# A change to a kernel

A Trainium2 kernel in raw Bass. Each change is traced through the code before it is run; then its result is given, and at the end why.

## The inputs

From the reference program:

~~~python
kernel_name = 'mk_prb_d1_jaxref_r8_d39e0a'
_drawn_inputs = setup_inputs
def setup_inputs(seed: int=0):
    np.random.seed(seed)
    _w = jnp.asarray
    def _L0_attn_setup():
        import jax, jax.numpy as jnp
        import numpy as np
        NUM_BUCKETS = 63
        def _rp_bucket(N):
            rel = jnp.arange(N)[None, :] - jnp.arange(N)[:, None]
            half = NUM_BUCKETS // 2
            return (jnp.clip(rel, -half, half) + half).astype(jnp.int32)
        key = jax.random.key(seed)
        ks = jax.random.split(key, 7)
        B, N, C, H = (4, 128, 128, 16)
        hd = C // H
        g = lambda k, shp, sc: jax.random.normal(k, shp, jnp.float32) * sc
        return {'x': g(ks[0], (B, N, C), 1.0), 'w_qkv': g(ks[1], (3 * C, C), C ** (-0.5)), 'w_proj': g(ks[2], (C, C), C ** (-0.5)), 'b_proj': jnp.zeros((C,), jnp.float32), 'rpe_q_table': g(ks[3], (H, hd, NUM_BUCKETS), 0.02), 'rpe_k_table': g(ks[4], (H, hd, NUM_BUCKETS), 0.02), 'rpe_v_table': g(ks[5], (H, NUM_BUCKETS, hd), 0.02)}
    _L0_attn_in = _L0_attn_setup()
    def _L0_ffn_setup():
        import jax, jax.numpy as jnp
        import numpy as np
        E = 64
        K = 6
        CAP = 64
        ROUTE_SCALE = 1.0
        key = jax.random.key(seed)
        ks = jax.random.split(key, 9)
        B, S, D, I = (2, 128, 128, 88)
        SI = 2 * I
        s = 0.02
        return {'x': jax.random.normal(ks[0], (B, S, D), jnp.float32), 'gate_w': jax.random.normal(ks[1], (E, D), jnp.float32) * s, 'gate_b': jnp.zeros((E,), jnp.float32), 'w1': jax.random.normal(ks[2], (E, I, D), jnp.float32) * s, 'w2': jax.random.normal(ks[3], (E, D, I), jnp.float32) * s, 'w3': jax.random.normal(ks[4], (E, I, D), jnp.float32) * s, 'ws1': jax.random.normal(ks[5], (SI, D), jnp.float32) * s, 'ws2': jax.random.normal(ks[6], (D, SI), jnp.float32) * s, 'ws3': jax.random.normal(ks[7], (SI, D), jnp.float32) * s}
    _L0_ffn_in = _L0_ffn_setup()
    _d = {'L0_attn_x': _L0_attn_in['x'], 'L0_attn_w_qkv': _L0_attn_in['w_qkv'], 'L0_attn_w_proj': _L0_attn_in['w_proj'], 'L0_attn_b_proj': _L0_attn_in['b_proj'], 'L0_attn_rpe_q_table': _L0_attn_in['rpe_q_table'], 'L0_attn_rpe_k_table': _L0_attn_in['rpe_k_table'], 'L0_attn_rpe_v_table': _L0_attn_in['rpe_v_table'], 'L0_ffn_gate_w': _L0_ffn_in['gate_w'], 'L0_ffn_gate_b': _L0_ffn_in['gate_b'], 'L0_ffn_w1': _L0_ffn_in['w1'], 'L0_ffn_w2': _L0_ffn_in['w2'], 'L0_ffn_w3': _L0_ffn_in['w3'], 'L0_ffn_ws1': _L0_ffn_in['ws1'], 'L0_ffn_ws2': _L0_ffn_in['ws2'], 'L0_ffn_ws3': _L0_ffn_in['ws3']}
    _x0 = _d['L0_attn_x']
    _d['L0_attn_x'] = jax.random.normal(jax.random.fold_in(jax.random.key(seed), 1), (4, 1024, 128), dtype=_x0.dtype)
    del _x0
    return _d
def setup_inputs(seed=0):
    import zlib
    import numpy as np
    out = dict(_drawn_inputs(seed))
    spreads = {'L0_attn_b_proj': (0.0, 0.367), 'L0_ffn_gate_b': (0.0, 0.8)}
    factors = {'L0_attn_rpe_q_table': 39.96,
     'L0_attn_rpe_k_table': 64.0,
     'L0_attn_rpe_v_table': 16.493,
     'L0_ffn_gate_w': 8.0,
     'L0_ffn_w1': 8.0,
     'L0_ffn_w2': 8.0,
     'L0_ffn_w3': 8.0,
     'L0_ffn_ws1': 8.0,
     'L0_ffn_ws2': 8.0,
     'L0_ffn_ws3': 8.0}
    for name, (base, spread) in spreads.items():
        noise = np.random.default_rng([zlib.crc32(name.encode()), seed]).standard_normal(out[name].shape)
        drawn = base * np.exp(spread * noise) if base else spread * noise
        out[name] = jnp.asarray(drawn.astype(out[name].dtype))
    for name, factor in factors.items():
        out[name] = (out[name] * factor).astype(out[name].dtype)
    return out
~~~

## The kernel

This version passes the check below. Parts that the changes do not touch are left out, as marked.

~~~python
from contextlib import ExitStack
import concourse.bass as bass
from concourse import mybir
F32 = mybir.dt.float32
BF16 = mybir.dt.bfloat16
I32 = mybir.dt.int32
ALU = mybir.AluOpType
ACT = mybir.ActivationFunctionType
AX = mybir.AxisListType
P = 128
COMBOS = 6
K_PART = [0, 0, 1, 1, 0, 2]
Q_PART = [0, 1, 0, 1, 2, 0]
TILE = 32
WIN = 3 * TILE
DIST = 4 * TILE - 1
ROW_M = 64
ROW_C = 67
ROW_K = 73
ROWS = 76
# ... lines 21 to 24 left out
def wait(eng, sem, value):
    if not isinstance(value, int) or value > 0:
        eng.wait_ge(sem, value)
# ... lines 28 to 33 left out
def value_kind(variant, s):
    if variant == 0:
        return 0
    if variant == 1:
# ... lines 38 to 45 stand in the diff
    G = T // 512
    H = 16
    HD = C // H
    HEADS = B * H
    NJ = N // P
    E = gate_b.shape[1]
    I = w1.shape[2]
    SC = float(HD) ** -0.5
    TOPK, CAP = 6, 64
# ... lines 55 to 57 left out
    with ctx:
        def sb(name, shape, dt=F32):
            return ctx.enter_context(nc.sbuf_tensor(name, shape, dt))
        def sem(name):
            return ctx.enter_context(nc.semaphore(name))
        def dram(name, shape, dt=F32):
            return nc.dram_tensor(name, shape, dt, kind="Internal").ap()
        q_stack = dram("q_stack", [H * HD, COMBOS, T], BF16)
# ... lines 66 to 72 stand in the diff
        dp_d = dram("dp_d", [DIST, DROW])
        xb_d = dram("xb_d", [E * CAP, C])
        yb_d = dram("yb_d", [E * CAP, C])
# ... lines 76 to 82 stand in the diff
        Qs = sb("Qs", [ROWS, 4, N], BF16)
        Ks = sb("Ks", [ROWS, 4, 2, N], BF16)
        Ksf = Ks[:, :, :, :].rearrange("p a b c -> p (a b c)")
        Qsf = Qs[:, :, :].rearrange("p a b -> p (a b)")
        tab = sb("tab", [ROWS, 4, 2, P], BF16)
        WT = sb("WT", [P, 4, NJ, WIN])
        Vst = sb("Vst", [P, 2, NJ, 8, 9])
        dq_e = sb("dq_e", [P, N])
        dq_s = sb("dq_s", [P, N])
        aj_e = sb("aj_e", [P, NJ, P])
        pa_s = sb("pa_s", [P, NJ, P])
        dp_e = sb("dp_e", [P, N])
        dp_s = sb("dp_s", [P, N])
# ... lines 96 to 99 left out
        ident = sb("ident", [P, P])
        zcol = sb("zcol", [P, 1])
# ... lines 102 to 104 left out
        yg = sb("yg", [P, TOPK, C])
# ... lines 106 to 108 left out
        ew2 = sb("ew2", [P, 2, 2 * C])
        exb = sb("exb", [P, 2, C])
        def cut(t, at, shape, dt=F32):
            n = 1
            for s in shape[1:]:
                n *= s
            w = n if dt == F32 else n // 2
            a = t[:, at:at + w]
            if dt != F32:
                a = a.bitcast(dt)
            names = " ".join("abcd"[:len(shape) - 1])
            kw = {"abcd"[k]: shape[k + 1] for k in range(len(shape) - 1)}
            return (a.rearrange(f"p ({names}) -> p {names}", **kw) if len(shape) > 2 else a), at + w
        at = 0
        LG, at = cut(PT, at, [P, NB, E])
        RB, at = cut(PT, at, [P, NB, E])
        RC, at = cut(PT, at, [P, NB, E])
        RD, at = cut(PT, at, [P, NB, E])
        ONf = ON[:, :, :].rearrange("p a b -> p (a b)")
        at = 0
        RV66, at = cut(ONf, at, [P, NB, E + 2])
        maskb, at = cut(ONf, at, [P, NB, E], BF16)
# ... lines 131 to 153 stand in the diff
        at = 0
        HG, at = cut(WTf, at, [P, 2, 512])
        wq_s, at = cut(WTf, at, [P, 3 * C + E])
        ws1_s, at = cut(WTf, at, [P, 2 * I])
        ws3_s, at = cut(WTf, at, [P, 2 * I])
        ws2_s, at = cut(WTf, at, [P, 2, C])
        bp_s, at = cut(WTf, at, [P, C])
        cqk, at = cut(WTf, at, [P, 2, 2 * H])
        st6, at = cut(WTf, at, [P, NB, 6])
        mean, at = cut(WTf, at, [P, NB])
# ... lines 164 to 189 stand in the diff
        xt_psum, xt_ready, qk_psum, qf_ready, kf_ready = (
            sem("xt_psum"), sem("xt_ready"), sem("qk_psum"), sem("qf_ready"), sem("kf_ready"))
        vg_psum, vg_copied = sem("vg_psum"), sem("vg_copied")
        sh_psum, sh_exp, sh_ready, z_psum, z_added = (
            sem("sh_psum"), sem("sh_exp"), sem("sh_ready"), sem("z_psum"), sem("z_added"))
        c_psum, cf_ready, cqk_scaled = sem("c_psum"), sem("cf_ready"), sem("cqk_scaled")
        q_cut, k_cut, c_cut, stacks_out = sem("q_cut"), sem("k_cut"), sem("c_cut"), sem("stacks_out")
        tv_psum, tv_ready, tabs_cut, tabs_out = (
            sem("tv_psum"), sem("tv_ready"), sem("tabs_cut"), sem("tabs_out"))
        route_max, route_exp, mask_ready, pos_psum, pos_read, idx_ready, wts_ready = (
            sem("route_max"), sem("route_exp"), sem("mask_ready"), sem("pos_psum"), sem("pos_read"),
            sem("idx_ready"), sem("wts_ready"))
        stack_in = [sem(f"stack_in{r}") for r in range(4)]
        wt_in = [sem(f"wt_in{r}") for r in range(4)]
        s1_ready, s1_read, s2_ready, s2_read = (
            sem("s1_ready"), sem("s1_read"), sem("s2_ready"), sem("s2_read"))
        accT_psum, mparts_ready, mrow_psum, mrow_ready = (
            sem("accT_psum"), sem("mparts_ready"), sem("mrow_psum"), sem("mrow_ready"))
        dq_psum, dq_copied, dq_out, dq_in = sem("dq_psum"), sem("dq_copied"), sem("dq_out"), sem("dq_in")
        aj_psum, aj_copied, aj_out = sem("aj_psum"), sem("aj_copied"), sem("aj_out")
        pa_out = [sem("pa_out0"), sem("pa_out1")]
        pa_in = sem("pa_in")
# ... lines 212 to 223 left out
        def iterations(eng, body):
# ... lines 225 to 229 left out
            yield
            with eng.Fori(HALF_LOOPS, LOOPS) as i:
                for r in range(4):
# ... lines 233 to 250 stand in the diff
            sp.dma_start(bp_s, b_proj.partition_broadcast(P)).then_inc(w_in, 16)
            sp.dma_start(gb_s, gate_b.partition_broadcast(P)).then_inc(w_in, 16)
# ... lines 253 to 264 stand in the diff
            sp.dma_start(dp_d[:, N:DROW], Z[0:DIST, 0:P]).then_inc(zeros_out, 16)
            sp.dma_start(pa_d.rearrange("(a p) n -> p a n", p=P), Z[:, :].rearrange("p (a n) -> p a n", n=P)).then_inc(zeros_out, 16)
            for n in range(E * CAP // 1024):
                sp.dma_start(xb_d[n * 1024:(n + 1) * 1024, :].rearrange("(p a) n -> p (a n)", p=P),
                             Z[:, :]).then_inc(zeros_out, 16)
            Zb = Z[0:H, :].bitcast(BF16)
# ... lines 271 to 298 stand in the diff
            def load_stacks(i, c):
                h, r = (4 * i + c) % HEADS, c % 4
                b, hh = batch_of(h), h % H
                tok = bass.ds(b * N, N)
                qs = q_stack.rearrange("(h d) n t -> h (d n) t", h=H)[bass.ds(hh, 1), :, tok].rearrange("a n t -> (a n) t")
                sp.dma_start(Qs[0:48, r, :], qs).then_inc(stack_in[r], 16)
                sp.dma_start(Qs[ROW_M:ROW_M + 9, r, :], q_far[bass.ds(hh, 1), :, tok].rearrange("a n t -> (a n) t")
                             ).then_inc(stack_in[r], 16)
                ks = k_stack.rearrange("(h d) n t -> h (d n) t", h=H)[bass.ds(hh, 1), :, tok].rearrange("a n t -> (a n) t")
                kf = k_far[bass.ds(hh, 1), :, tok].rearrange("a (v n) t -> n (a v) t", v=2)
                for v in range(2):
# ... lines 310 to 316 stand in the diff
            def window_out(c, i, part):
                h = 4 * i + c
                sp.wait_ge(s2_read, SLOTS * h + 8 * part + 8)
                wait(sp, pa_in, 16 * h)
                for s in range(4):
                    src = rows(PT[:, :], 0, PT[TILE * s:TILE * s + TILE, 0:1].ap)
                    base = PT[TILE * s:TILE * s + TILE, TILE * s + 4 * part * (N + P):TILE * s + 4 * part * (N + P) + WIN]
                    src = rows(base, base.offset, [list(base.ap[0]), [N + P, 4], [1, WIN]])
                    sp.dma_start(shear(s, 4 * part, 4 * part + 4, pa_d), src).then_inc(pa_out[part], 16)
# ... lines 326 to 383 left out
            sp.wait_ge(ex_out, 32 * (E // 2))
            for p in range(2):
                sp.wait_ge(ew_in[p], 64 * (E // 4 + 1))
            for _ in steps:
                pass
            sp.wait_ge(stack_in[0], 96 * (HEADS // 4 + 1))
            ov = out.rearrange("b (j p) c -> p (b j) c", p=P)
            with sp.Fori(0, G) as g:
                sp.wait_ge(pj_add, g + 1)
                sp.dma_start(ov[:, bass.ds(g * 4, 4), :], X[:, bass.ds(g * 4, 4), :]).then_inc(stored, 16)
# ... lines 394 to 461 stand in the diff
                for k in range(TOPK):
                    pool.indirect_dma_start(
                        out=xb_d, out_offset=bass.IndirectOffsetOnAxis(ap=idx[:, blk, k:k + 1], axis=0),
                        in_=XNA[:, blk, :], in_offset=None, bounds_check=E * CAP - 1, oob_is_err=False,
                    ).then_inc(scattered, 16)
            pool.wait_ge(ex_out, 32 * (E // 2))
            pool.memset(yg[:, :, :], 0.0).then_inc(y_added, 1)
            for blk in range(NB):
# ... lines 470 to 479 left out
                pool.wait_ge(gathered, 16 * TOPK * (blk + 1))
# ... lines 481 to 483 left out
                ystep(4, yg[:, 0, :], yg[:, 0, :], yg[:, 2, :], ALU.add)
                ystep(5, X[:, blk, :], X[:, blk, :], yg[:, 0, :], ALU.add)
        @block.tensor
# ... lines 487 to 529 stand in the diff
                mm(PS[:, m, :], trib, maskb[:, 8 * m:8 * m + 8, :].rearrange("p a e -> p (a e)"), stop=False)
                mm(PS[:, m, :], oneb, prevb[:, 8 * m:8 * m + 8, :].rearrange("p a e -> p (a e)"),
                   start=False).then_inc(pos_psum, 1)
# ... lines 533 to 690 left out
            with pe.Fori(0, G) as g:
# ... lines 692 to 697 left out
                for q in range(4):
                    ins = mm(PS[:, 1, q * P:(q + 1) * P], accm[:, 1, q * P:(q + 1) * P], wp[:, :], start=q == 0)
                ins.then_inc(pj_y, 1)
        @block.scalar
# ... lines 702 to 725 stand in the diff
            act.wait_ge(wts_ready, 1)
            act.wait_ge(pads_set, 1)
            def exps(i, c, u):
# ... lines 729 to 731 left out
                if half == 0:
                    wait(act, pv_done, NJ * (h - 1) + J + 1)
                    wait(act, pa_out[J // 4], 64 * h)
# ... lines 735 to 761 left out
            with act.Fori(0, E // 4) as k:
                for p in range(2):
# ... lines 764 to 767 left out
                    act.activation(dq_e[0:I, 256 + p * P:256 + p * P + P], PS[0:I, 7, 0:P], ACT.Exp, scale=-1.0).then_inc(ex_e, 1)
            for _ in steps:
                pass
            with act.Fori(0, G) as g:
                act.wait_ge(pj_T, g + 1)
                act.wait_ge(pj_y, g)
                act.activation(accm[:, 1, 0:512], PS[:, 0, :], ACT.Copy).then_inc(pj_Tc, 1)
        @block.vector
        def _(dve):
            n = [0]
            def step(ins):
# ... lines 779 to 785 stand in the diff
            for a in range(2):
                ins = dve.tensor_copy(TV[:, :, 4 * a:4 * a + 4, :].rearrange("p h v d -> p v h d"),
                                      PS[:, a, :].rearrange("p (v h d) -> p v h d", v=4, h=H))
            ins.then_inc(tv_ready, 1)
            dve.wait_ge(x_in, 64)
            with dve.Fori(0, NB) as k:
                dve.bn_stats(st6[:, bass.ds(k, 1), :].rearrange("p a s -> p (a s)"),
                             X[:, bass.ds(k, 1), :].rearrange("p a c -> p (a c)")).then_inc(bn_done, 1)
            dve.wait_ge(bn_done, NB)
# ... lines 795 to 801 left out
            step(dve.tensor_scalar(mean, mean, 0.5, None, ALU.mult))
            step(dve.tensor_scalar(rstd, rstd, 1e-5, None, ALU.add))
            dve.sem_inc(stats_ready, 1)
# ... lines 805 to 834 stand in the diff
                    src = PS[:, 3 + a, 0:384].rearrange("p (q n) -> p q n", q=2)
                    for q in range(2):
                        dve.tensor_copy(
                            VRf[:, bass.ds(g // 2, 1), bass.ds((g % 2) * 4 + 2 * a + q, 1), :, :].rearrange("p b j h d -> p (b j h) d"),
# ... lines 839 to 857 stand in the diff
            dve.wait_ge(vg_copied, G)
            step(dve.tensor_reduce(rmax, LG, AX.X, ALU.max))
            step(dve.tensor_tensor(RB, LG, over_e(rmax), ALU.subtract))
# ... lines 861 to 907 left out
            def iteration(i, c, peeled):
                h = 4 * i + c
                on = lambda m: (not peeled) or 0 <= c + m < HEADS
                for s in range(SLOTS):
                    if on(1):
                        dve.wait_ge(s1_ready, SLOTS * (h + 1) + s + 1)
                        dst = accm[:, (c + 1) % 2, 512 * (s % 2):512 * (s % 2) + 512]
# ... lines 915 to 933 left out
                    if s == 4 and on(0):
                        wait(dve, pv_done, NJ * (h - 1))
                        v = VR[:, bass.ds(batch_of(h), 1), bass.ds(h % H, 1), :, :].rearrange("p b h j d -> p (b h j) d")
                        t = TV[:, bass.ds(h % H, 1), :, :].rearrange("p h v d -> p (h v) d")
                        dve.tensor_tensor(Vst[:, c % 2, :, :, 0:HD], v.unsqueeze(2).broadcast_to([P, NJ, 8, HD]),
                                          t.unsqueeze(1).broadcast_to([P, NJ, 8, HD]), ALU.add).then_inc(v_ready, 1)
                    if s == 6 and on(-2):
                        hh = h - 2
                        dve.wait_ge(fin_psum, h - 1)
                        o = MISC[:, 0:128].rearrange("p (a b) -> p a b", a=NJ)
                        dve.reciprocal(rden[:, :], o[:, :, HD]).then_inc(rden_ready, 1)
                        dve.wait_ge(rden_ready, h - 1)
                        dst = ON[:, :, :].rearrange("p (b j) (h d) -> p b h j d", b=B, h=H)[
                            :, bass.ds(batch_of(hh), 1), bass.ds(hh % H, 1), :, :].rearrange("p b h j d -> p (b h j) d")
                        dve.tensor_tensor(dst, o[:, :, 0:HD], rden[:, :].unsqueeze(2).broadcast_to([P, NJ, HD]),
                                          ALU.mult).then_inc(on_ready, 1)
                    if s == 9 and on(2):
                        dve.wait_ge(aj_psum, h + 3)
                        wait(dve, aj_out, 16 * (h + 2))
                        dve.tensor_copy(aj_e[:, :, :].rearrange("p a b -> p (a b)"), MISC).then_inc(aj_copied, 1)
                    if s == 12 and on(-1):
                        dve.wait_ge(dp_psum, h)
                        wait(dve, dp_out, 16 * (h - 1))
                        dve.tensor_copy(dp_e[:, :], MISC).then_inc(dp_copied, 1)
# ... lines 958 to 982 left out
            with dve.Fori(0, G) as g:
# ... lines 984 to 986 left out
                dve.tensor_tensor(X[:, bass.ds(g * 4, 4), :], X[:, bass.ds(g * 4, 4), :],
                                  PS[:, 1, :].rearrange("p (a c) -> p a c", a=4), ALU.add).then_inc(pj_add, 1)
def kernel(**inputs):
# ... lines 990 to 993 left out
    H, HD, NBK = a["attn_rpe_q_table"].shape
    C = H * HD
    E, D = a["ffn_gate_w"].shape
    I = a["ffn_w1"].shape[1]
# ... lines 998 to 1006 stand in the diff
            t[h, :, 0, h] = table[h, :, lower]
# ... lines 1008 to 1017 stand in the diff
            k = value_kind(v, s)
            if k is not None:
                vmask[k, v, TILE * s:TILE * s + TILE] = 1
# ... lines 1021 to 1025 left out
    arrays = {
        "x": a["attn_x"],
        "wqkvg": np.concatenate([wqkv.T, a["ffn_gate_w"].T], axis=1),
        "w_proj": a["attn_w_proj"].T,
# ... lines 1030 to 1037 stand in the diff
        "w1": a["ffn_w1"].transpose(2, 0, 1),
        "w3": a["ffn_w3"].transpose(2, 0, 1),
        "w2": a["ffn_w2"].transpose(2, 0, 1),
        "ws1": a["ffn_ws1"].T,
        "ws3": a["ffn_ws3"].T,
# ... lines 1043 to 1049 stand in the diff
    }
    nc = bacc.Bacc("TRN2", target_bir_lowering=False, num_devices=1)
    args, feed = [], {}
    for name, v in arrays.items():
        v = np.ascontiguousarray(v)
        feed[f"in_{name}"] = v
        args.append(nc.dram_tensor(f"in_{name}", v.shape, mybir.dt.from_np(v.dtype), kind="ExternalInput").ap())
# ... lines 1057 to 1060 left out
~~~

## The check

Each version is built for the chip and then run in the instruction-level simulator with its race detector on. The run must end, and the outputs must be finite and agree with the reference within bounds. A version can fail by a data race, a semaphore race, a deadlock, NaN or inf, wrong values, a read of memory that it has not written, or a refusal by the build. The simulator fills memory that was never written with NaN and refuses most reads of bytes that still belong to an earlier tile.

## Change 1, to the kernel above

~~~diff
--- before.py
+++ after.py
@@ -38,8 +38,8 @@
         return 1
     r = {2: -1, 3: 4}.get(variant, variant - 4)
     return None if abs(s - r) <= 1 else (0 if s < r else 1)
-def program(nc, x, wqkvg, w_proj, b_proj, rk_far, rq_far, rk_rows, rq_rows, rv_rows, rv_far,
-            gate_b, w1, w3, w2, ws1, ws3, ws2, ident_c, tri_c, part_c, kconst_c, vmask_c, slot_c, out):
+def program(nc, x, wqkvg, w_proj, b_proj, rk_far, rq_far, rk_dist, rq_dist, rv_rows, rv_far,
+            gate_b, w1, w3, w2, ws1, ws3, ws2, ident_c, tri_c, kconst_c, vmask_c, slot_c, out):
     B, N, C = x.shape
     T = B * N
     NB = T // P
@@ -66,7 +66,7 @@
         k_stack = dram("k_stack", [H * HD, COMBOS, T], BF16)
         q_far = dram("q_far", [H, 9, T], BF16)
         k_far = dram("k_far", [H, 6, T], BF16)
-        tab_stack = dram("tab_stack", [48, H, 2, P], BF16)
+        tab_stack = dram("tab_stack", [H * HD, COMBOS, 2, P], BF16)
         dq_d = dram("dq_d", [DIST, DROW])
         aj_d = dram("aj_d", [N, P])
         pa_d = dram("pa_d", [N, P])
@@ -76,7 +76,7 @@
         X = sb("X", [P, NB, C])
         XNA = sb("XNA", [P, NB, C])
         VR = sb("VR", [P, B, H, NJ, HD])
-        ON = sb("ON", [P, NB, C])
+        ON = sb("ON", [P, max(NB, 32), C])
         TV = sb("TV", [P, H, 8, HD])
         PT = sb("PT", [P, TILE + NJ * N + TILE])
         accm = sb("accm", [P, 2, N])
@@ -131,23 +131,24 @@
         assert at <= NB * C
         accf = accm[:, :, :].rearrange("p a b -> p (a b)")
         prevb, at = cut(accf, 0, [P, NB, E], BF16)
-        at = 0
-        XN, at = cut(accf, at, [P, 4, C])
-        XT, at = cut(accf, at, [P, 512])
+        pas = pa_s[:, :, :].rearrange("p a b -> p (a b)")
+        XN, at = cut(accf, 0, [P, 4, C])
+        XT, at = cut(accf, at, [P, 2, 512])
         QF, at = cut(accf, at, [P, 512])
-        KF, at = cut(accf, at, [P, 512])
-        at = 0
-        CF, at = cut(dq_e, at, [P, 512])
-        QR, at = cut(dq_e, at, [P, 512])
-        at = 0
-        KR, at = cut(dp_e, at, [P, 512])
-        CR, at = cut(dp_e, at, [P, 512])
-        at = 0
-        QP, at = cut(dq_s, at, [P, 3, 512], BF16)
-        at = 0
-        KP, at = cut(dp_s, at, [P, 3, 512], BF16)
-        pas = pa_s[:, :, :].rearrange("p a b -> p (a b)")
-        CP, at = cut(pas, 0, [P, 3, 512], BF16)
+        CF, QR = dq_e[:, 0:512], dq_e[:, 512:N]
+        KR, CR = dp_e[:, 0:512], dp_e[:, 512:N]
+        QP = [cut(dq_s, 0, [P, 3, 512], BF16)[0]]
+        KP = [cut(dp_s, 0, [P, 3, 512], BF16)[0]]
+        CP = [cut(pas, 0, [P, 3, 512], BF16)[0]]
+        fz = 0
+        QP1, fz = cut(ONf, fz, [P, 3, 512], BF16)
+        KP1, fz = cut(ONf, fz, [P, 3, 512], BF16)
+        CP1, fz = cut(ONf, fz, [P, 3, 512], BF16)
+        QP.append(QP1)
+        KP.append(KP1)
+        CP.append(CP1)
+        KF, fz = cut(ONf, fz, [P, 512])
+        Z, fz = cut(ONf, fz, [P, 1024])
         aje = aj_e[:, :, :].rearrange("p a b -> p (a b)")
         EX, at = cut(aje, 0, [P, 2, 512])
         WTf = WT[:, :, :, :].rearrange("p a b c -> p (a b c)")
@@ -164,26 +165,28 @@
         rstd, at = cut(WTf, at, [P, NB])
         tmpn, at = cut(WTf, at, [P, 2, NB])
         assert at <= 3072
-        Vf = Vst[:, :, :, :, :].rearrange("p a b c d -> p (a b c d)")
+        ygf = yg[:, :, :].rearrange("p a b -> p (a b)")
         at = 0
-        gb_s, at = cut(Vf, at, [P, E])
-        slot_s, at = cut(Vf, at, [P, E])
-        trib, at = cut(Vf, at, [P, P], BF16)
-        oneb, at = cut(Vf, at, [P, P], BF16)
-        rmax, at = cut(Vf, at, [P, NB])
-        rsum, at = cut(Vf, at, [P, NB])
-        top8, at = cut(Vf, at, [P, NB, 8])
-        assert at <= 1152
+        gb_s, at = cut(ygf, at, [P, E])
+        slot_s, at = cut(ygf, at, [P, E])
+        trib, at = cut(ygf, at, [P, P], BF16)
+        oneb, at = cut(ygf, at, [P, P], BF16)
+        rmax, at = cut(ygf, at, [P, NB])
+        rsum, at = cut(ygf, at, [P, NB])
+        top8, at = cut(ygf, at, [P, NB, 8])
+        assert at <= TOPK * C
         vm_s = dp_s[0:2, 0:8 * P]
         ewf = ew[:, :, :].rearrange("p a b -> p (a b)")
         rvf_s = ewf[0:2, 0:C]
-        part_s = sb("part_s", [48, 2, 3])
+        tres = exb
+        tprt, _ = cut(ew2[:, :, :].rearrange("p a b -> p (a b)"), 0, [P, 3, 2, P], BF16)
         PS = ctx.enter_context(nc.psum_tensor("PS", [P, 8, 512], F32))
         MISC = PS[:, 6:8, :].rearrange("p a b -> p (a b)")
         w_in, x_in, c_in, tabs_in = sem("w_in"), sem("x_in"), sem("c_in"), sem("tabs_in")
-        zero_set, one_set, zeros_out = sem("zero_set"), sem("one_set"), sem("zeros_out")
+        zero_set, one_set, zeros_out, zcol_set, k_zeroed = (
+            sem("zero_set"), sem("one_set"), sem("zeros_out"), sem("zcol_set"), sem("k_zeroed"))
         psum_zeroed, pads_set, kconst_in = sem("psum_zeroed"), sem("pads_set"), sem("kconst_in")
-        dve_step, pool_step, cut_step = sem("dve_step"), sem("pool_step"), sem("cut_step")
+        dve_step, cut_step, tab_step = sem("dve_step"), sem("cut_step"), sem("tab_step")
         bn_done, max_step, rden_ready = sem("bn_done"), sem("max_step"), sem("rden_ready")
         stats_ready, rstd_ready = sem("stats_ready"), sem("rstd_ready")
         xn_ready, xna_copied = sem("xn_ready"), sem("xna_copied")
@@ -233,18 +236,41 @@
                     body(i, 2 + r, False)
             for h in range(HEADS - 2, HEADS + 2):
                 body(0, h, True)
+        def groups(eng, body):
+            body(0, 0)
+            if G > 2:
+                with eng.Fori(0, (G - 2) // 2) as k:
+                    body(2 * k + 1, 1)
+                    body(2 * k + 2, 0)
+            body(G - 1, 1)
+        def after(g, n=1):
+            return not isinstance(g, int) or g + n < G
         def batch_of(h):
             b = h // H
             return b if isinstance(h, int) else nc.s_assert_within(
                 b, 0, B - 1, skip_runtime_bounds_check_because="the loops' heads are below HEADS")
         def rows(t, offset, pattern):
             return bass.AP(t.tensor, offset, pattern)
+        STORES = 16 * (3 + 3 + 4)
         ZEROS = 16 * (5 + E * CAP // 1024 + 3 * (T // 1024))
         block = ctx.enter_context(nc.Block())
         @block.sync
         def _(sp):
+            def parts_out(dst, src, part, sem_):
+                for n in range(0, COMBOS, 2):
+                    a, b = part[n], part[n + 1]
+                    s = src[:, a:a + 1, :].ap
+                    view = bass.AP(src.tensor, src[:, a:a + 1, :].offset,
+                                   [list(s[0]), [(b - a) * src.ap[1][0], 2], list(s[-1])])
+                    sp.dma_start(dst[:, n:n + 2, :], view).then_inc(sem_, 16)
+            xv = x.rearrange("b (j p) c -> p (b j) c", p=P)
+            for g in range(4):
+                n = NB // 4
+                sp.dma_start(X[:, n * g:n * g + n, :], xv[:, n * g:n * g + n, :]).then_inc(x_in, 16)
+            for dst, src in ((tres[:, 0, :], rk_dist), (tres[:, 1, :], rq_dist), (ident[:, :], ident_c)):
+                sp.dma_start(dst, src).then_inc(tabs_in, 16)
             for dst, src in ((wq_s, wqkvg), (ws1_s, ws1), (ws3_s, ws3), (wp[:, :], w_proj),
-                             (ident[:, :], ident_c), (cqk[:, 0, :], rk_far), (cqk[:, 1, :], rq_far)):
+                             (cqk[:, 0, :], rk_far), (cqk[:, 1, :], rq_far)):
                 sp.dma_start(dst, src).then_inc(w_in, 16)
             sp.dma_start(ws2_s[0:I], ws2.rearrange("c i d -> i c d")).then_inc(w_in, 16)
             sp.dma_start(RV[0:DIST, :, :], rv_rows).then_inc(w_in, 16)
@@ -253,12 +279,10 @@
             sp.dma_start(slot_s, slot_c.partition_broadcast(P)).then_inc(w_in, 16)
             sp.dma_start(vm_s, vmask_c).then_inc(w_in, 16)
             sp.dma_start(rvf_s, rv_far).then_inc(w_in, 16)
-            xv = x.rearrange("b (j p) c -> p (b j) c", p=P)
-            for g in range(4):
-                n = NB // 4
-                sp.dma_start(X[:, n * g:n * g + n, :], xv[:, n * g:n * g + n, :]).then_inc(x_in, 16)
+            sp.wait_ge(tabs_cut, 1)
+            parts_out(tab_stack[:, :, 0, :], tprt[:, :, 0, :], K_PART, tabs_out)
+            parts_out(tab_stack[:, :, 1, :], tprt[:, :, 1, :], Q_PART, tabs_out)
             sp.wait_ge(zero_set, 1)
-            Z = dp_e
             sp.dma_start(dq_d[:, 0:N], Z[0:DIST, :]).then_inc(zeros_out, 16)
             sp.dma_start(dq_d[:, N:DROW], Z[0:DIST, 0:P]).then_inc(zeros_out, 16)
             sp.dma_start(dp_d[:, 0:N], Z[0:DIST, :]).then_inc(zeros_out, 16)
@@ -271,28 +295,20 @@
             for n in range(3):
                 for m in range(T // 1024):
                     sp.dma_start(q_far[:, n, m * 1024:(m + 1) * 1024], Zb[:, 0:1024]).then_inc(zeros_out, 16)
-            sp.wait_ge(zeros_out, ZEROS)
-            with sp.Fori(0, G) as g:
+            def stores(g, p):
                 tok = bass.ds(g * 512, 512)
                 sp.wait_ge(q_cut, g + 1)
-                for n, part in enumerate(Q_PART):
-                    sp.dma_start(q_stack[:, n, tok], QP[:, part, :]).then_inc(stacks_out, 16)
+                parts_out(q_stack[:, :, tok], QP[p], Q_PART, stacks_out)
                 sp.wait_ge(k_cut, g + 1)
-                for n, part in enumerate(K_PART):
-                    sp.dma_start(k_stack[:, n, tok], KP[:, part, :]).then_inc(stacks_out, 16)
+                parts_out(k_stack[:, :, tok], KP[p], K_PART, stacks_out)
                 sp.wait_ge(c_cut, g + 1)
-                for n in range(3):
-                    for m in range(2):
-                        sp.dma_start(q_far[:, 3 + 3 * m + n, tok],
-                                     CP[16 * m:16 * m + 16, n, :]).then_inc(stacks_out, 16)
-                        sp.dma_start(k_far[:, 3 * m + n, tok],
-                                     CP[32 + 16 * m:48 + 16 * m, n, :]).then_inc(stacks_out, 16)
-            sp.wait_ge(stacks_out, 24 * 16 * G)
-            sp.wait_ge(tabs_cut, 2)
-            for n, t in ((0, Ksf), (1, Qsf)):
-                sp.dma_start(tab_stack[:, :, n, :],
-                             t[0:48, 0:H * P].rearrange("p (h n) -> p h n", h=H)).then_inc(tabs_out, 16)
-            sp.wait_ge(tabs_out, 32)
+                for m in range(2):
+                    sp.dma_start(q_far[:, 3 + 3 * m:6 + 3 * m, tok], CP[p][16 * m:16 * m + 16, :, :]).then_inc(stacks_out, 16)
+                    sp.dma_start(k_far[:, 3 * m:3 * m + 3, tok], CP[p][32 + 16 * m:48 + 16 * m, :, :]).then_inc(stacks_out, 16)
+            groups(sp, stores)
+            sp.wait_ge(zeros_out, ZEROS)
+            sp.wait_ge(stacks_out, STORES * G)
+            sp.wait_ge(tabs_out, 96)
             sp.wait_ge(pads_set, 1)
             sp.wait_ge(kconst_in, 64)
             sp.wait_ge(wts_ready, 1)
@@ -310,7 +326,8 @@
                     sp.dma_start(Ks[0:48, r, v, :], ks).then_inc(stack_in[r], 16)
                 sp.dma_start(Ks[ROW_K:ROWS, r, :, :], kf).then_inc(stack_in[r], 16)
                 sp.dma_start(tab[0:48, r, :, :],
-                             tab_stack[:, bass.ds(hh, 1), :, :].rearrange("p a v n -> p (a v) n")).then_inc(stack_in[r], 16)
+                             tab_stack.rearrange("(h d) n v p -> h (d n) v p", h=H)[bass.ds(hh, 1), :, :, :].rearrange(
+                                 "a n v p -> (a n) v p")).then_inc(stack_in[r], 16)
             def shear(s, J0, J1, t):
                 return rows(t, (P * J0 + TILE * s) * P + TILE - 1,
                             [[P - 1, TILE], [P * P, J1 - J0], [1, WIN]])
@@ -394,68 +411,38 @@
             sp.wait_ge(stored, 16 * G)
         @block.gpsimd
         def _(pool):
-            n = [0]
-            def step(ins):
-                n[0] += 1
-                ins.then_inc(pool_step, 1)
-                pool.wait_ge(pool_step, n[0])
-            pool.memset(dp_e[:, :], 0.0).then_inc(zero_set, 1)
+            pool.memset(Z, 0.0).then_inc(zero_set, 1)
             pool.dma_start(trib, tri_c).then_inc(c_in, 16)
-            pool.dma_start(part_s[:, :, :], part_c).then_inc(c_in, 16)
             pool.memset(oneb, 1.0).then_inc(one_set, 1)
-            pool.wait_ge(c_in, 32)
-            pool.wait_ge(zeros_out, ZEROS)
-            zero_row = zcol[:, :].broadcast_to([P, 512])
-            step(pool.memset(zcol[:, :], 0.0))
-            with pool.Fori(0, G) as g:
-                pool.wait_ge(xn_ready, g + 1)
-                pool.tensor_copy(XNA[:, bass.ds(g * 4, 4), :], XN).then_inc(xna_copied, 1)
-                for m, (F, R, Pt, rdy, done, np_) in enumerate(
-                        ((KF, KR, KP, kf_ready, k_cut, P), (CF, CR, CP, cf_ready, c_cut, 64))):
-                    def gstep(ins, k):
-                        ins.then_inc(cut_step, 1)
-                        pool.wait_ge(cut_step, g * 8 + (4 * m + k))
-                    pool.wait_ge(rdy, g + 1)
-                    pool.wait_ge(stacks_out, 24 * 16 * g)
-                    gstep(pool.tensor_tensor(Pt[0:np_, 0, :], F[0:np_, :], zero_row[0:np_, :], ALU.add), 1)
-                    gstep(pool.tensor_tensor(R[0:np_, :], F[0:np_, :], Pt[0:np_, 0, :], ALU.subtract), 2)
-                    gstep(pool.tensor_tensor(Pt[0:np_, 1, :], R[0:np_, :], zero_row[0:np_, :], ALU.add), 3)
-                    gstep(pool.tensor_tensor(R[0:np_, :], R[0:np_, :], Pt[0:np_, 1, :], ALU.subtract), 4)
-                    pool.tensor_tensor(Pt[0:np_, 2, :], R[0:np_, :], zero_row[0:np_, :], ALU.add).then_inc(done, 1)
-            res = Ksf[0:48, 4 * N:8 * N].bitcast(F32)
-            prt = Ksf[0:48, 2 * N:4 * N]
-            mul = Qsf[0:48, 2 * N:4 * N]
-            for m, (src, dst) in enumerate(((rk_rows, Ksf), (rq_rows, Qsf))):
-                part = dst[0:48, 0:H * P]
-                pool.dma_start(res, src).then_inc(tabs_in, 16)
-                pool.wait_ge(tabs_in, 16 * (m + 1))
-                if m == 1:
-                    step(pool.tensor_scalar(res, res, SC, None, ALU.mult))
-                step(pool.tensor_copy(prt, res))
-                step(pool.tensor_tensor(res, res, prt, ALU.subtract))
-                step(pool.tensor_scalar(part, prt, part_s[:, m, 0:1], None, ALU.mult))
-                for k in (1, 2):
-                    step(pool.tensor_copy(prt, res))
-                    if k == 1:
-                        step(pool.tensor_tensor(res, res, prt, ALU.subtract))
-                    step(pool.tensor_scalar(mul, prt, part_s[:, m, k:k + 1], None, ALU.mult))
-                    ins = pool.tensor_tensor(part, part, mul, ALU.add)
-                    if k == 1:
-                        step(ins)
-                ins.then_inc(tabs_cut, 1)
-                pool.wait_ge(tabs_cut, m + 1)
-            pool.wait_ge(tabs_out, 32)
-            pool.wait_ge(wts_ready, 1)
+            pool.memset(Ks[:, :, :, :], 0.0).then_inc(k_zeroed, 1)
+            pool.wait_ge(k_zeroed, 1)
+            for r in range(4):
+                pool.dma_start(Ks[ROW_M:ROW_K, r, :, :], kconst_c).then_inc(kconst_in, 16)
             pool.memset(Qs[:, :, :], 1.0)
             pool.memset(tab[:, :, :, :], 0.0)
             for J in range(2):
                 pool.memset(Vst[:, J, :, :, :], 1.0)
+            pool.memset(zcol[:, :], 0.0).then_inc(zcol_set, 1)
+            pool.wait_ge(zcol_set, 1)
+            zero_row = zcol[:, :].broadcast_to([P, 512])
+            pool.wait_ge(c_in, 16)
+            def group(g, p):
+                pool.wait_ge(xn_ready, g + 1)
+                pool.tensor_copy(XNA[:, bass.ds(g * 4, 4), :], XN).then_inc(xna_copied, 1)
+                for m, (F, R, Pt, rdy, done, np_) in enumerate(
+                        ((KF, KR, KP[p], kf_ready, k_cut, P), (CF, CR, CP[p], cf_ready, c_cut, 64))):
+                    def gstep(ins, k):
+                        ins.then_inc(cut_step, 1)
+                        pool.wait_ge(cut_step, g * 6 + (3 * m + k))
+                    pool.wait_ge(rdy, g + 1)
+                    gstep(pool.tensor_tensor(R[0:np_, :], F[0:np_, :], Pt[0:np_, 0, :], ALU.subtract), 1)
+                    gstep(pool.tensor_tensor(Pt[0:np_, 1, :], R[0:np_, :], zero_row[0:np_, :], ALU.add), 2)
+                    gstep(pool.tensor_tensor(R[0:np_, :], R[0:np_, :], Pt[0:np_, 1, :], ALU.subtract), 3)
+                    pool.tensor_tensor(Pt[0:np_, 2, :], R[0:np_, :], zero_row[0:np_, :], ALU.add).then_inc(done, 1)
+            groups(pool, group)
+            pool.wait_ge(wts_ready, 1)
             pool.memset(PT[:, 0:TILE], 0.0)
-            pool.memset(PT[:, TILE + NJ * N:], 0.0)
-            pool.memset(Ks[:, :, :, :], 0.0).then_inc(pads_set, 1)
-            pool.wait_ge(pads_set, 1)
-            for r in range(4):
-                pool.dma_start(Ks[ROW_M:ROW_K, r, :, :], kconst_c).then_inc(kconst_in, 16)
+            pool.memset(PT[:, TILE + NJ * N:], 0.0).then_inc(pads_set, 1)
             pool.wait_ge(idx_ready, 1)
             pool.wait_ge(xna_copied, G)
             for blk in range(NB):
@@ -487,43 +474,53 @@
         def _(pe):
             def mm(o, l, r, start=True, stop=True):
                 return pe.matmul(o, l, r, start=start, stop=stop, skip_group_check=True)
-            pe.wait_ge(w_in, 16 * 14)
+            pe.wait_ge(w_in, 16 * 13)
+            pe.wait_ge(tabs_in, 48)
             for v in range(8):
                 ins = mm(PS[:, v // 4, (v % 4) * P:(v % 4 + 1) * P], vm_s[:, v * P:(v + 1) * P], rvf_s,
                          start=v % 4 == 0)
             ins.then_inc(tv_psum, 1)
             pe.wait_ge(tv_ready, 1)
             pe.wait_ge(cqk_scaled, 1)
-            with pe.Fori(0, G) as g:
+            def transposes(g):
                 pe.wait_ge(xn_ready, g + 1)
-                pe.wait_ge(z_added, g)
+                wait(pe, z_added, g - 1)
                 for q in range(4):
                     ins = pe.transpose(PS[:, 0, q * P:(q + 1) * P], XN[:, q, :], ident[:, :])
                 ins.then_inc(xt_psum, 1)
-                pe.wait_ge(xt_ready, g + 1)
-                pe.wait_ge(cf_ready, g)
-                mm(PS[:, 1, :], wq_s[:, 0:C], XT).then_inc(qk_psum, 1)
-                pe.wait_ge(sh_ready, 2 * g)
-                mm(PS[:, 2, :], wq_s[:, C:2 * C], XT).then_inc(qk_psum, 1)
-                pe.wait_ge(vg_copied, g)
-                for q in range(4):
-                    ins = mm(PS[:, 3 + q // 2, (q % 2) * 192:(q % 2) * 192 + 192], XT[:, q * P:(q + 1) * P],
-                             wq_s[:, 2 * C:3 * C + E], start=q % 2 == 0)
-                ins.then_inc(vg_psum, 1)
-                mm(PS[0:I, 5, :], ws1_s[:, 0:I], XT)
-                mm(PS[0:I, 6, :], ws3_s[:, 0:I], XT).then_inc(sh_psum, 1)
-                mm(PS[0:I, 7, :], ws1_s[:, I:2 * I], XT)
-                pe.wait_ge(kf_ready, g + 1)
-                mm(PS[0:I, 2, :], ws3_s[:, I:2 * I], XT).then_inc(sh_psum, 1)
-                pe.wait_ge(qf_ready, g + 1)
-                mm(PS[0:32, 1, :], cqk[:, 0, :], QF)
-                mm(PS[32:64, 1, :], cqk[:, 1, :], KF).then_inc(c_psum, 1)
+            def shared_out(g):
                 pe.wait_ge(sh_ready, 2 * g + 2)
                 for q in range(4):
                     for a in range(2):
                         ins = mm(PS[:, 0, q * P:(q + 1) * P], HG[0:I, a, q * P:(q + 1) * P], ws2_s[0:I, a, :],
                                  start=q == 0 and a == 0, stop=a == 1)
                 ins.then_inc(z_psum, 1)
+            def group(g, p):
+                XTp = XT[:, p, :]
+                pe.wait_ge(xt_ready, g + 1)
+                wait(pe, cf_ready, g)
+                mm(PS[:, 1, :], wq_s[:, 0:C], XTp).then_inc(qk_psum, 1)
+                wait(pe, vg_copied, g)
+                for q in range(4):
+                    ins = mm(PS[:, 3 + q // 2, (q % 2) * 192:(q % 2) * 192 + 192], XT[:, p, q * P:(q + 1) * P],
+                             wq_s[:, 2 * C:3 * C + E], start=q % 2 == 0)
+                ins.then_inc(vg_psum, 1)
+                if not isinstance(g, int) or g > 0:
+                    shared_out(g - 1)
+                mm(PS[:, 2, :], wq_s[:, C:2 * C], XTp).then_inc(qk_psum, 1)
+                mm(PS[0:I, 5, :], ws1_s[:, 0:I], XTp)
+                mm(PS[0:I, 6, :], ws3_s[:, 0:I], XTp).then_inc(sh_psum, 1)
+                mm(PS[0:I, 7, :], ws1_s[:, I:2 * I], XTp)
+                pe.wait_ge(kf_ready, g + 1)
+                mm(PS[0:I, 2, :], ws3_s[:, I:2 * I], XTp).then_inc(sh_psum, 1)
+                if after(g):
+                    transposes(g + 1)
+                pe.wait_ge(qf_ready, g + 1)
+                mm(PS[0:32, 1, :], cqk[:, 0, :], QF)
+                mm(PS[32:64, 1, :], cqk[:, 1, :], KF).then_inc(c_psum, 1)
+            transposes(0)
+            groups(pe, group)
+            shared_out(G - 1)
             pe.wait_ge(mask_ready, 1)
             pe.wait_ge(z_added, G)
             for m in range(NB // 8):
@@ -702,24 +699,33 @@
         def _(act):
             act.wait_ge(stats_ready, 1)
             act.activation(rstd, rstd, ACT.Sqrt).then_inc(rstd_ready, 1)
-            with act.Fori(0, G) as g:
+            def columns(g, p):
                 act.wait_ge(xt_psum, g + 1)
-                act.wait_ge(sh_psum, 2 * g)
-                act.activation(XT, PS[:, 0, :], ACT.Copy).then_inc(xt_ready, 1)
+                wait(act, sh_psum, 2 * g - 2)
+                act.activation(XT[:, p, :], PS[:, 0, :], ACT.Copy).then_inc(xt_ready, 1)
+            def group(g, p):
                 act.wait_ge(qk_psum, 2 * g + 1)
-                act.wait_ge(q_cut, g)
-                act.wait_ge(c_psum, g)
-                act.activation(QF, PS[:, 1, :], ACT.Copy, scale=SC).then_inc(qf_ready, 1)
+                wait(act, stacks_out, STORES * (g - 1))
+                wait(act, q_cut, g)
+                wait(act, c_psum, g)
+                act.activation(QF, PS[:, 1, :], ACT.Copy, scale=SC)
+                act.activation(QP[p][:, 0, :], PS[:, 1, :], ACT.Copy, scale=SC).then_inc(qf_ready, 1)
                 act.wait_ge(qk_psum, 2 * g + 2)
-                act.wait_ge(k_cut, g)
-                act.activation(KF, PS[:, 2, :], ACT.Copy).then_inc(kf_ready, 1)
-                act.wait_ge(sh_ready, 2 * g)
+                wait(act, k_cut, g)
+                act.activation(KF, PS[:, 2, :], ACT.Copy)
+                act.activation(KP[p][:, 0, :], PS[:, 2, :], ACT.Copy).then_inc(kf_ready, 1)
+                wait(act, sh_ready, 2 * g)
                 for a in range(2):
                     act.wait_ge(sh_psum, 2 * g + a + 1)
                     act.activation(EX[0:I, a, :], PS[0:I, 5 + 2 * a, :], ACT.Exp, scale=-1.0).then_inc(sh_exp, 1)
+                if after(g):
+                    columns(g + 1, 1 - p)
                 act.wait_ge(c_psum, g + 1)
-                act.wait_ge(c_cut, g)
-                act.activation(CF[0:64, :], PS[0:64, 1, :], ACT.Copy).then_inc(cf_ready, 1)
+                wait(act, c_cut, g)
+                act.activation(CF[0:64, :], PS[0:64, 1, :], ACT.Copy)
+                act.activation(CP[p][0:64, 0, :], PS[0:64, 1, :], ACT.Copy).then_inc(cf_ready, 1)
+            columns(0, 0)
+            groups(act, group)
             act.wait_ge(route_max, 1)
             act.activation(RB[:, :, :].rearrange("p a e -> p (a e)"), RB[:, :, :].rearrange("p a e -> p (a e)"),
                            ACT.Exp).then_inc(route_exp, 1)
@@ -779,7 +785,13 @@
                 n[0] += 1
                 ins.then_inc(dve_step, 1)
                 dve.wait_ge(dve_step, n[0])
-            dve.wait_ge(w_in, 16 * 14)
+            dve.wait_ge(tabs_in, 48)
+            step(dve.tensor_scalar(tres[:, 1, :], tres[:, 1, :], SC, None, ALU.mult))
+            for k in range(2):
+                step(dve.tensor_copy(tprt[:, k, :, :], tres[:, :, :]))
+                step(dve.tensor_tensor(tres[:, :, :], tres[:, :, :], tprt[:, k, :, :], ALU.subtract))
+            dve.tensor_copy(tprt[:, 2, :, :], tres[:, :, :]).then_inc(tabs_cut, 1)
+            dve.wait_ge(w_in, 16 * 13)
             dve.tensor_copy(identb[:, :], ident[:, :])
             dve.tensor_scalar(cqk[:, 1, :], cqk[:, 1, :], SC, None, ALU.mult).then_inc(cqk_scaled, 1)
             dve.wait_ge(tv_psum, 1)
@@ -805,30 +817,35 @@
             dve.wait_ge(rstd_ready, 1)
             step(dve.reciprocal(rstd, rstd))
             base = n[0]
-            PER = 10
-            with dve.Fori(0, G) as g:
+            def rows_of(g):
+                wait(dve, xt_psum, g)
+                wait(dve, xna_copied, g)
+                for q in range(4):
+                    ins = dve.tensor_scalar(XN[:, q, :], X[:, bass.ds(g * 4 + q, 1), :].rearrange("p a c -> p (a c)"),
+                                            mean[:, bass.ds(g * 4 + q, 1)], rstd[:, bass.ds(g * 4 + q, 1)],
+                                            ALU.subtract, ALU.mult)
+                ins.then_inc(xn_ready, 1)
+            def shared_add(g):
+                dve.wait_ge(z_psum, g + 1)
+                dve.tensor_tensor(X[:, bass.ds(g * 4, 4), :], X[:, bass.ds(g * 4, 4), :],
+                                  PS[:, 0, :].rearrange("p (q c) -> p q c", q=4), ALU.add).then_inc(z_added, 1)
+            PER = 9
+            def group(g, p):
                 k = [0]
                 def gstep(ins):
                     k[0] += 1
                     ins.then_inc(dve_step, 1)
                     dve.wait_ge(dve_step, g * PER + (base + k[0]))
-                dve.wait_ge(xt_psum, g)
-                dve.wait_ge(xna_copied, g)
-                for q in range(4):
-                    ins = dve.tensor_scalar(XN[:, q, :], X[:, bass.ds(g * 4 + q, 1), :].rearrange("p a c -> p (a c)"),
-                                            mean[:, bass.ds(g * 4 + q, 1)], rstd[:, bass.ds(g * 4 + q, 1)],
-                                            ALU.subtract, ALU.mult)
-                ins.then_inc(xn_ready, 1)
+                if after(g):
+                    rows_of(g + 1)
                 dve.wait_ge(xn_ready, g + 1)
                 dve.tensor_tensor(X[:, bass.ds(g * 4, 4), :], X[:, bass.ds(g * 4, 4), :],
                                   bp_s[:, :].unsqueeze(1).broadcast_to([P, 4, C]), ALU.add)
                 dve.wait_ge(qf_ready, g + 1)
-                dve.wait_ge(stacks_out, 24 * 16 * g)
-                gstep(dve.tensor_copy(QP[:, 0, :], QF))
-                gstep(dve.tensor_tensor(QR, QF, QP[:, 0, :], ALU.subtract))
-                gstep(dve.tensor_copy(QP[:, 1, :], QR))
-                gstep(dve.tensor_tensor(QR, QR, QP[:, 1, :], ALU.subtract))
-                dve.tensor_copy(QP[:, 2, :], QR).then_inc(q_cut, 1)
+                gstep(dve.tensor_tensor(QR, QF, QP[p][:, 0, :], ALU.subtract))
+                gstep(dve.tensor_copy(QP[p][:, 1, :], QR))
+                gstep(dve.tensor_tensor(QR, QR, QP[p][:, 1, :], ALU.subtract))
+                dve.tensor_copy(QP[p][:, 2, :], QR).then_inc(q_cut, 1)
                 dve.wait_ge(vg_psum, g + 1)
                 VRf = VR[:, :, :, :, :].rearrange("p b h j d -> p b j h d")
                 for a in range(2):
@@ -839,19 +856,21 @@
                             src[:, q, 0:C].rearrange("p (h d) -> p h d", h=H))
                     ins = dve.tensor_copy(LG[:, bass.ds(g * 4 + 2 * a, 2), :], src[:, :, C:C + E])
                 ins.then_inc(vg_copied, 1)
+                if not isinstance(g, int) or g > 0:
+                    shared_add(g - 1)
                 for a in range(2):
                     dve.wait_ge(sh_exp, 2 * g + a + 1)
                     gstep(dve.tensor_scalar(EX[0:I, a, :], EX[0:I, a, :], 1.0, None, ALU.add))
                     gstep(dve.reciprocal(EX[0:I, a, :], EX[0:I, a, :]))
-                    if a == 0:
-                        dve.wait_ge(z_psum, g)
                     gstep(dve.tensor_tensor(EX[0:I, a, :], PS[0:I, 5 + 2 * a, :], EX[0:I, a, :], ALU.mult))
                     dve.tensor_tensor(HG[0:I, a, :], PS[0:I, 6 if a == 0 else 2, :], EX[0:I, a, :], ALU.mult).then_inc(sh_ready, 1)
-                dve.wait_ge(z_psum, g + 1)
-                dve.tensor_tensor(X[:, bass.ds(g * 4, 4), :], X[:, bass.ds(g * 4, 4), :],
-                                  PS[:, 0, :].rearrange("p (q c) -> p q c", q=4), ALU.add).then_inc(z_added, 1)
-            assert k[0] == PER
+                assert k[0] == PER
+            rows_of(0)
+            groups(dve, group)
+            shared_add(G - 1)
             n[0] = base + PER * G
+            dve.wait_ge(zeros_out, ZEROS)
+            dve.wait_ge(stacks_out, STORES * G)
             def over_e(a):
                 return a.unsqueeze(2).broadcast_to([P, NB, E])
             dve.wait_ge(z_added, G)
@@ -998,9 +1017,8 @@
     f32 = np.float32
     def by_distance(table, sign):
         return table[..., np.clip(sign * (np.arange(P) - (DIST // 2)), -31, 31) + 31]
-    def stack_rows(table, sign):
-        t = by_distance(table, sign).transpose(1, 0, 2)
-        return np.repeat(t, COMBOS, axis=0).reshape(COMBOS * HD, H * P)
+    def rows_by_distance(table, sign):
+        return by_distance(table, sign).reshape(C, P)
     def far(table, lower, upper):
         t = np.zeros((H, HD, 2, H), f32)
         for h in range(H):
@@ -1008,10 +1026,6 @@
             t[h, :, 1, h] = table[h, :, upper]
         return t.reshape(C, 2 * H)
     wqkv = a["attn_w_qkv"]
-    part = np.zeros((COMBOS * HD, 2, 3), f32)
-    for r in range(COMBOS * HD):
-        part[r, 0, K_PART[r % COMBOS]] = 1
-        part[r, 1, Q_PART[r % COMBOS]] = 1
     vmask = np.zeros((2, 8, P), f32)
     for v in range(8):
         for s in range(4):
@@ -1030,8 +1044,8 @@
         "b_proj": a["attn_b_proj"].reshape(1, C),
         "rk_far": far(a["attn_rpe_k_table"], 0, NBK - 1),
         "rq_far": far(a["attn_rpe_q_table"], NBK - 1, 0),
-        "rk_rows": stack_rows(a["attn_rpe_k_table"], -1),
-        "rq_rows": stack_rows(a["attn_rpe_q_table"], 1),
+        "rk_dist": rows_by_distance(a["attn_rpe_k_table"], -1),
+        "rq_dist": rows_by_distance(a["attn_rpe_q_table"], 1),
         "rv_rows": by_distance(a["attn_rpe_v_table"].transpose(0, 2, 1), -1).transpose(2, 0, 1)[:DIST],
         "rv_far": np.stack([a["attn_rpe_v_table"][:, 0].reshape(C), a["attn_rpe_v_table"][:, NBK - 1].reshape(C)]),
         "gate_b": a["ffn_gate_b"].reshape(1, E),
@@ -1043,7 +1057,6 @@
         "ws2": a["ffn_ws2"].T.reshape(2, I, D),
         "ident_c": np.eye(P, dtype=f32),
         "tri_c": np.triu(np.ones((P, P), f32), 1),
-        "part_c": part,
         "kconst_c": kc,
         "vmask_c": vmask.reshape(2, 8 * P),
         "slot_c": (np.arange(E) * 64 + 1).astype(f32).reshape(1, E),
~~~

### Trace

**Step 1. Hunks in order.**
- Arguments: `rk_dist`/`rq_dist` replace the stacked tables, and `part_c` goes.
- DRAM: `tab_stack` becomes [128, 6, 2, 128].
- `ON`: [P, max(NB,32), C].
- Aliases: `XT` gets two slots. `QP`, `KP`, `CP` become pairs with the second copy in `ONf`. `KF` and `Z` move to `ONf`. Routing constants move from `Vst` to `yg`. `tres` is `exb`, `tprt` lies in `ew2`.
- Semaphores: `zcol_set`, `k_zeroed`, `tab_step` added, `pool_step` gone.
- `groups`, `after`, `STORES` added.
- SP: load order, `parts_out`, new `stores`, waits moved to after the loop, `tab` load view.
- Pool: memsets moved early, table cutting removed, per-group cut shortened.
- PE, ACT, DVE: group loop software-pipelined over PSUM banks 0 to 7.
- Host: tables by distance.

**Step 2. Sizes.** T=4096, G=8, NB=32. `ONf` has 4096 words: three bf16 cuts of 768 make 2304, `KF` ends at 2816, `Z` at 3840. `accf`: 512+1024+512 = 2048, exactly full. `yg`: 64·4+32+32+256 = 576 of 768. `tprt` needs 384 words of 512. All fit, and `ON` keeps its size since NB is 32.

**Step 3. Load counts.** `w_in`: six, then ws2, RV, b_proj, gate_b, slot, vmask, rv_far, which is 13, and the visible waits say `16 * 13`. `tabs_in` gets three DMAs, 48. `c_in` is one, 16. `ZEROS` = 16·(5+4+12) against 2+2+1+4+12 DMAs: equal.

**Step 4. Tables.** Is the row order kept? The old rows were d·6+n. Now row h·8+d with dim n is viewed as `h (d n) v p`; the d stride of 1536 is six n strides of 256, so they merge into the same order. `SC` still scales table 1. `K_PART` pairs are (0,0),(1,1),(0,2) and `Q_PART` pairs (0,1),(0,1),(2,0), the last with a negative source step that stays inside parts 2 and 0. Three DMAs per table give 96, matching `tabs_out`. Values agree.

**Step 5. Loop helper.** `body(0,0)`, then k=0..2 gives (1,1),(2,0)…(5,1),(6,0), then (7,1). Parity is g%2 throughout. DVE `gstep` count: 3+6 = 9 = `PER`. Pool: 3+3 = 6 per group. Both right.

**Step 6. Bank 0.** It holds transposes(g+1) and z(g-1). Can z overwrite unread columns? In group 1 PE waits `xt_ready` 2 before `shared_out(0)`. transposes(2) waits `z_added` 1, so DVE has read z(0). In the last trip no transposes follow; `shared_out(7)` waits `sh_ready` 16, whose DVE producer comes after `shared_add(6)` on that strict FIFO engine. Bank 0 holds.

**Step 7. Other banks.** Bank 1: q(g) waits `cf_ready` g, and the c matmul waits `qf_ready`, incremented by the second ACT read. Bank 2: k(g) follows `shared_out(g-1)`, which waited `sh_ready` 2g; the shared matmul waits `kf_ready`. Banks 5, 6 and 7 come after that same wait. Banks 3 and 4 wait `vg_copied`. No conflict appears.

**Step 8. Progress.** DVE group 0 runs `rows_of(1)` after `xt_psum` 1 and `xna_copied` 1, both reachable. PE group 0 then finds `xn_ready` 2, and ACT gets `xt_psum` 2 before needing `c_psum` 1. Middle trip g=3: DVE waits `z_psum` 3, produced by PE in group 3 after `sh_ready` 6, finished by DVE group 2. In group 7 neither side expects an eighth transposition. No cycle.

**Step 9. Working buffers.** `XT[1-p]` is rewritten after `sh_psum` 2g, so all group g-1 readers are done. `HG` is rewritten after `z_psum` g. `QF`, `KF` and `CF` wait on their cut and on `c_psum`. These are ordered.

**Step 10. Double-buffered parts.** Who protects the DMA reads of `QP[p]`, `KP[p]`, `CP[p]` from group g-2? Only ACT's `wait(act, stacks_out, STORES * (g - 1))`. `STORES` is 160: ten DMAs of 16. For g=2 ACT waits for 160, then writes `QP[0][:, 0, :]`.

SP issues stores(0): three Q, three K, four C, all adding to `stacks_out`. It then waits only `q_cut` 2, and issues the Q stores of group 1 onto the same semaphore. `sp.wait_ge(stacks_out, STORES * G)` stands after the loop, so nothing between groups waits for stores(0) to land.

Can `q_cut` 2 come before ACT's wait passes? It comes from DVE group 1, which needs `qf_ready` 2. ACT produced that in its own group 1 after `wait(act, stacks_out, 0)`, already met. So stores(1) can be in flight while ACT group 2 waits for 160. Nine finished DMAs of group 0 plus one of group 1 give 160, with one C or K store of group 0 still reading.

**Step 11. Does the SP queue close this?** No. The Trainium skill's DMA page says completion is not FIFO per issuing engine, and that two in-flight DMAs sharing a semaphore can satisfy the earlier threshold together; it asks for one semaphore per in-flight slot. Each store runs on several DMA engines that finish independently, so the increments of two stores in flight need not keep order. The following `wait(act, q_cut, g)` proves that group g-1 is cut, which lets its increments in rather than keeping them out. The old code waited for `24 * 16 * g` before cutting group g, so no later store could have been issued; that property has gone. In the steady loop g=5 waits 640 while stores(4) may add to stores(3).

**Step 12. Remaining places.** `RV66` and `maskb` overlap the second parts, `KF` and `Z`; DVE now waits `zeros_out` and the full `stacks_out` of 1280 first, a total nothing else adds to. The scatter into `xb_d` follows `idx_ready`, hence `zeros_out`. `kconst` DMAs follow `k_zeroed`. The routing body is left out, so `yg` lifetimes are judged only by `wts_ready`, which Pool waits before its later `yg` memset.

**Step 13. Weighing.** Layout, arithmetic, banks and progress hold. The one fault is the cumulative wait on `stacks_out` with two groups of stores in flight, which different increments can meet. The reuse of `QP`/`KP`/`CP` under a live DMA read is its consequence, so a data-race report is the second candidate. The forecast is a semaphore race, on `stacks_out` at ACT's wait from group 2 onward.

Verdict before the run: it fails with a semaphore race (chance of passing: 13 in 100).

### Result

The version failed with a semaphore race.

~~~text
SemaphoreRace: Activation (I-9854) waits for semaphore $140 stacks_out >= 160, which can be met by SP (I-102) (incremented it to 16), SP (I-103) (incremented it to 32), SP (I-104) (incremented it to 48), SP (I-106) (incremented it to 64), SP (I-107) (incremented it to 80), SP (I-108) (incremented it to 96), SP (I-110) (incremented it to 112), SP (I-111) (incremented it to 128), SP (I-112) (incremented it to 144), SP (I-113) (incremented it to 160) and also by SP (I-110) (incremented it to 112), SP (I-111) (incremented it to 128), SP (I-112) (incremented it to 144), SP (I-113) (incremented it to 160), SP (I-130) (incremented it to 176), SP (I-135) (incremented it to 192), SP (I-140) (incremented it to 208), SP (I-142) (incremented it to 224), SP (I-143) (incremented it to 240), SP (I-144) (incremented it to 256): on hardware the wait may pass after either.
~~~

## Trying a fix

Step 10 found it: the message's 160 on `stacks_out` is met by I-102 to I-113, or with I-102 to I-108 missing, by I-130 to I-144 of the next group. Each parity needs its own semaphore; the two final waits follow.

~~~diff
--- before.py
+++ after.py
@@ -197,5 +197,6 @@
             sem("sh_psum"), sem("sh_exp"), sem("sh_ready"), sem("z_psum"), sem("z_added"))
         c_psum, cf_ready, cqk_scaled = sem("c_psum"), sem("cf_ready"), sem("cqk_scaled")
-        q_cut, k_cut, c_cut, stacks_out = sem("q_cut"), sem("k_cut"), sem("c_cut"), sem("stacks_out")
+        q_cut, k_cut, c_cut = sem("q_cut"), sem("k_cut"), sem("c_cut")
+        stacks_out = [sem("stacks_out0"), sem("stacks_out1")]
         tv_psum, tv_ready, tabs_cut, tabs_out = (
             sem("tv_psum"), sem("tv_ready"), sem("tabs_cut"), sem("tabs_out"))
@@ -299,14 +300,15 @@
                 tok = bass.ds(g * 512, 512)
                 sp.wait_ge(q_cut, g + 1)
-                parts_out(q_stack[:, :, tok], QP[p], Q_PART, stacks_out)
+                parts_out(q_stack[:, :, tok], QP[p], Q_PART, stacks_out[p])
                 sp.wait_ge(k_cut, g + 1)
-                parts_out(k_stack[:, :, tok], KP[p], K_PART, stacks_out)
+                parts_out(k_stack[:, :, tok], KP[p], K_PART, stacks_out[p])
                 sp.wait_ge(c_cut, g + 1)
                 for m in range(2):
-                    sp.dma_start(q_far[:, 3 + 3 * m:6 + 3 * m, tok], CP[p][16 * m:16 * m + 16, :, :]).then_inc(stacks_out, 16)
-                    sp.dma_start(k_far[:, 3 * m:3 * m + 3, tok], CP[p][32 + 16 * m:48 + 16 * m, :, :]).then_inc(stacks_out, 16)
+                    sp.dma_start(q_far[:, 3 + 3 * m:6 + 3 * m, tok], CP[p][16 * m:16 * m + 16, :, :]).then_inc(stacks_out[p], 16)
+                    sp.dma_start(k_far[:, 3 * m:3 * m + 3, tok], CP[p][32 + 16 * m:48 + 16 * m, :, :]).then_inc(stacks_out[p], 16)
             groups(sp, stores)
             sp.wait_ge(zeros_out, ZEROS)
-            sp.wait_ge(stacks_out, STORES * G)
+            for p in range(2):
+                sp.wait_ge(stacks_out[p], STORES * G // 2)
             sp.wait_ge(tabs_out, 96)
             sp.wait_ge(pads_set, 1)
@@ -706,5 +708,5 @@
             def group(g, p):
                 act.wait_ge(qk_psum, 2 * g + 1)
-                wait(act, stacks_out, STORES * (g - 1))
+                wait(act, stacks_out[p], STORES // 2 * (g - p))
                 wait(act, q_cut, g)
                 wait(act, c_psum, g)
@@ -871,5 +873,6 @@
             n[0] = base + PER * G
             dve.wait_ge(zeros_out, ZEROS)
-            dve.wait_ge(stacks_out, STORES * G)
+            for p in range(2):
+                dve.wait_ge(stacks_out[p], STORES * G // 2)
             def over_e(a):
                 return a.unsqueeze(2).broadcast_to([P, NB, E])
~~~

For group g ACT waits for 80 * (g - p), exactly the earlier groups of its parity. The next increments on that semaphore need `q_cut` g + 1, which follows this wait, so none can stand in. Each semaphore ends at 640, where SP and DVE wait. The risks are one more semaphore, a left-out use of `stacks_out`, and a later fault hidden by the early stop; none is visible in the printed group loop. Chance of passing: 77 in 100.

The patched version passed the check.

The run confirms that the check passes with a pair of semaphores and the threshold `STORES // 2 * (g - p)`; the patched version was not run on a chip. The patch cures the fault and gives up none of the overlap: ACT still waits only for stores up to group g - 2. The two final waits were not tested apart from the rest. The printed lines show no other place to mend.

## Why change 1 failed

An increment that a wait for at least a count leaves out is safe when it is ordered after the wait, or after the increments that the wait counted. The next group's stores on `stacks_out` were ordered after neither. In the passing kernel DVE waited for `24 * 16 * g` before cutting group g, and SP issued no store of group g before `q_cut` g + 1. Every store of g was therefore ordered after the increments that DVE's wait counted, and Pool's wait for the same count was safe for that reason too.

A chip could be harmed (not run): the Trainium skill's DMA page reports stale data when two DMAs in flight share one semaphore, and here ACT could overwrite parts still being read.

The trace in hindsight. The forecast before the first run was right. Steps 10 and 11 decided it. Step 10 replaced one DMA of group 0 where the message shows six replaced; both combinations reach 160.

Step 8 is false in "neither side expects an eighth transposition": with G = 8, `transposes(7)` is the eighth and runs in group 6; a ninth is what nobody expects. Its finding of no cycle stands.

Step 11 is false of Pool's wait where it says of the old code that "no later store could have been issued". The Q stores of group g needed only `q_cut` from DVE and could be in flight at Pool's wait. They were safe because they were ordered after the increments that it counted. What step 11 says of the new code, that two in-flight DMAs sharing a semaphore can satisfy the earlier threshold together, stands.

Step 12 left the `yg` lifetimes open because the routing body is left out. The patched version leaves the banks, tables, aliases and routing constants as the change made them and passes, so the check finds no second fault there. The second candidate in step 13, a race on `QP`/`KP`/`CP`, has the same cause and is not reported in the patched version.

To carry over. When a change double-buffers the source of DMA stores, check whether the next group's stores can add to the semaphore whose count is meant to prove that the earlier group landed, without being ordered after that wait or after the increments that it counts. One semaphore per buffer, with reuse gated on its full count, closes this case.
